# Two-layer typed graph attention with gated relational message passing

A Trainium2 kernel in raw Bass, and a series of changes to it. Each change is traced through the code, then its result is given.

The kernel first runs a table loop of 7 steps: TensorE fills PSUM banks job by job, ScalarE and VectorE share the copies out, and `sp` stores the results into `qtab` and `ktab`. The first layer then takes 28 rounds of 112 nodes and 2048 edges: Pool gathers key and value rows into `kv`, VectorE scores and weighs them, TensorE aggregates with one-hot matmuls, and ScalarE does the exponentials and many copies out of PSUM. Each round also normalises its nodes and stores `x1tab` and `mtab`, from which a second set of 28 rounds aggregates messages into `out`. Buffers such as `kv`, `idx`, `onehot` and `xb` have two slots chosen by the parity of the round. Every order between engines and DMAs comes from semaphores that only count upward and are compared with thresholds that are fixed or computed from the step or round number.

## The inputs

The reference program's inputs, by name, type and shape:

~~~text
x: float32 [3125, 256]
src: int32 [50000]
dst: int32 [50000]
edge_type_16: int32 [50000]
edge_type_5: int32 [50000]
edge_weight1: float32 [50000, 1]
node_type_3: int32 [3125]
L0_gnn_Wk: float32 [3, 256, 256]
L0_gnn_Wq: float32 [3, 256, 256]
L0_gnn_Wv: float32 [3, 256, 256]
L0_gnn_Ratt: float32 [5, 8, 32, 32]
L0_gnn_Rmsg: float32 [5, 8, 32, 32]
L0_gnn_pri: float32 [5, 8]
L0_gnn_Wa: float32 [3, 256, 256]
L0_gnn_skip: float32 [3]
L1_gnn_weight: float32 [16, 256, 256]
L1_gnn_gate_weight: float32 [16, 256, 1]
~~~

## The kernel

This version passes the check below. Parts that the changes do not touch are left out, as marked.

~~~python
from contextlib import ExitStack
import concourse.bass as bass
from concourse import mybir
F32 = mybir.dt.float32
I32 = mybir.dt.int32
ALU = mybir.AluOpType
ACT = mybir.ActivationFunctionType
AX = mybir.AxisListType
P = 128
C = 256
HALVES = C // P
H, D = 8, 32
NT, ET, RT = 3, 5, 16
N, E = 3125, 50000
NODES = 112
ROUNDS = -(-N // NODES)
NPAD = ROUNDS * NODES
U = 16
G, GU = 4, 4
ROUND_EDGES = P * U
EPAD = E + ROUND_EDGES
COUNT_COLS = -(-E // P)
FAR = 1 << 20
BIG = 1e30
ROW = 2 * C + H
SUPER = 4
STEPS = ROUNDS // SUPER
EPS = 1e-5
CHUNKS = RT // 2
LAST = ROUNDS // 2 - 1
STAGES = 2
FIELDS = 6
class Round:
    def __init__(self, eng, i, par):
        self.eng, self.i, self.par = eng, i, par
        self.number = 2 * i + par
        self.done = 2 * i + (par + 1)
        self.before = 2 * i + (par - 1)
        self.first = isinstance(i, int) and self.number == 0
        self.final = isinstance(i, int) and self.number == ROUNDS - 1
    def loads(self, n):
        return self.i * (16 * n) + 16 * n
    def stores_before(self):
        return self.i * 32 + 16 * self.par
    def last(self):
        return Round(self.eng, self.i, 0) if self.par else Round(self.eng, self.i - 1, 1)
    def next(self):
        return Round(self.eng, self.i, 1) if self.par == 0 else Round(self.eng, self.i + 1, 0)
def settle(eng, sem):
    eng.wait_ge(sem, 1)
def wait(eng, sem, value):
    if not (isinstance(value, int) and value <= 0):
        eng.wait_ge(sem, value)
def build(nc, x, nt_rows, rec, norm, dst_grid, Wk, Wq, Wv, Ratt, Rmsg, pri, Wa, skip, Wr, gate_w, out):
    ktab = nc.dram_tensor("kv_table", [NPAD * ET, 2 * C], F32).ap()
    qtab = nc.dram_tensor("query_table", [NPAD, C], F32).ap()
    x1tab = nc.dram_tensor("x1_table", [NPAD, C], F32).ap()
    mtab = nc.dram_tensor("message_table", [NPAD * RT, C], F32).ap()
# ... lines 59 to 61 left out
    with ctx:
        def sb(name, shape, dt=F32):
            return ctx.enter_context(nc.sbuf_tensor(name, shape, dt))
        def sem(name):
            return ctx.enter_context(nc.semaphore(name))
        def sems(name, n):
            return [sem(f"{name}{k}") for k in range(n)]
        arena = sb("arena", [P, 2 * U * ROW])
# ... lines 70 to 76 left out
        SN = SUPER * NODES
# ... lines 78 to 85 left out
        wa = sb("wa", [P, NT, HALVES, C])
        onehot = sb("onehot", [P, 2, U, NODES])
        xm = onehot[:, :, :, :].rearrange("p a b c -> p (a b c)")[:NODES, 0:NT * SUPER * C].rearrange(
            "p (t s c) -> p t s c", t=NT, s=SUPER)
        onehotT = sb("onehotT", [P, U, P])
        tstage = sb("tstage", [P, 2, ET, 2 * C])
        qstage = sb("qstage", [P, SUPER, C])
        recs = sb("recs", [P, ROUNDS, U, FIELDS], I32)
        norms = sb("norms", [P, ROUNDS, U])
        dstl = sb("dstl", [P, ROUNDS, U])
        edge_mask = sb("edge_mask", [P, ROUNDS, 2, U])
        reach = sb("reach", [P, ROUNDS, 2, U])
        cell = sb("cell", [P, 2, ROUNDS, U])
# ... lines 99 to 122 left out
        S = sb("S", [P, H, U])
        masks = sb("masks", [P, 2, H, U])
        FB = sb("FB", [P, 2, H, U])
# ... lines 126 to 146 left out
        bank = [ctx.enter_context(nc.psum_tensor(f"bank{k}", [P, 512], F32)) for k in range(8)]
# ... lines 148 to 154 left out
        cnt_summed, starts_ready, meta_ready, mask_ready = (sem(n) for n in (
            "cnt_summed", "starts_ready", "meta_ready", "mask_ready"))
        xm_ready, xm_used, t_filled, t_act, t_dve = (sem(n) for n in (
            "xm_ready", "xm_used", "t_filled", "t_act", "t_dve"))
        t_stored, q_stored = sems("t_stored", 2), sems("q_stored", 2)
        q_loaded, x_loaded = sems("q_loaded", 2), sems("x_loaded", 2)
        idx_ready, oh_ready = sems("idx_ready", 2), sem("oh_ready")
        kv_landed = [sems(f"kv_landed{p}_", G) for p in range(2)]
        ohT_filled, ohT_ready = sems("ohT_filled", G), sems("ohT_ready", G)
        qe_ready, qe_used = sems("qe_ready", U // 2), sems("qe_used", U // 2)
        prod, scored = sems("prod", G), sems("scored", G)
        masks_ready, scanned, carryT, carry_copied = (sem(n) for n in (
            "masks_ready", "scanned", "carryT", "carry_copied"))
# ... lines 168 to 175 left out
            "wa_done", "xs_ready", "z_ready", "st_ready", "mv_ready", "sd_ready", "rstd_ready", "x1_ready"))
        x1T_filled, x1T_ready, gate_psum, eg_ready, eg1_ready, gate_ready = (sem(n) for n in (
            "x1T_filled", "x1T_ready", "gate_psum", "eg_ready", "eg1_ready", "gate_ready"))
        m_filled, m_evac = sems("m_filled", CHUNKS), sems("m_evac", CHUNKS)
        m_stored = sems("m_stored", STAGES)
        x1_stored = sem("x1_stored")
        l_idx, l_oh0, l_oh, l_agg = sems("l_idx", 2), sem("l_oh0"), sem("l_oh"), sem("l_agg")
        l_landed = [sems(f"l_landed{p}_", G) for p in range(2)]
        l_x = sems("l_x", 2)
        l_z, l_st, l_mv, l_sd, l_rstd, l_y = (sem(n) for n in (
            "l_z", "l_st", "l_mv", "l_sd", "l_rstd", "l_y"))
        l_out = sem("l_out")
        block = ctx.enter_context(nc.Block())
        JOBS = ([("xT", t, h) for t in range(NT) for h in range(HALVES)]
                + [("kvT", k, h) for k in range(2) for h in range(HALVES)]
                + [("q", s) for s in range(SUPER)]
                + [("tab", s, q) for s in range(SUPER) for q in range(5)])
        NJ = len(JOBS)
        def on_act(k):
            return JOBS[k][0] in ("xT", "q") or (JOBS[k][0] == "tab" and (JOBS[k][1] + JOBS[k][2]) % 2 == 0)
        A_IDX, D_IDX = {}, {}
# ... lines 197 to 199 left out
        NA, ND = len(A_IDX), len(D_IDX)
        def rounds(eng, body):
            for par in range(2):
                body(Round(eng, 0, par))
            with eng.Fori(1, LAST) as i:
                for par in range(2):
                    body(Round(eng, i, par))
            for par in range(2):
                body(Round(eng, LAST, par))
        def table_part(eng, s, job, b):
            _, t, q = job
            st = tstage[:NODES, t % 2, :, :]
            wait(eng, t_stored[t % 2], s * 32 + 16 * (t // 2))
            if q < 4:
                return st[:, 0:4, q * P:(q + 1) * P], b[:NODES, :].rearrange("p (r n) -> p r n", r=4)
            return st[:, 4, :], b[:NODES, :]
        @block.sync
        def _(sp):
            sp.dma_start(grid_i, dst_grid).then_inc(ld_grid, 16)
            sp.dma_start(x_all, x.rearrange("(j p) c -> p j c", p=NODES)).then_inc(ld_x, 16)
            for k, w in enumerate((Wk, Wv, Wq)):
                sp.dma_start(w_in[k], w.rearrange("t (h p) n -> p t h n", p=P)).then_inc(ld_w, 16)
            sp.wait_ge(zeroed, 1)
            for k, r in enumerate((Ratt, Rmsg)):
                for h in range(H):
# ... lines 225 to 227 left out
            for h in range(H):
                q = D * (h % 4)
                sp.dma_start(pris[q:q + D, h // 4, :], pri[h:h + 1, :].to_broadcast([D, ET])).then_inc(ld_rel, 16)
            sp.wait_ge(starts_ready, 1)
            with sp.Fori(0, ROUNDS) as j:
                s = sp.value_load(starts[0:1, bass.ds(j, 1)], min_val=0, max_val=E)
                sp.dma_start(recs[:, bass.ds(j, 1), :, :].rearrange("p j u f -> p (j u f)"),
                             rec[bass.ds(s, ROUND_EDGES), :].rearrange("(p u) f -> p (u f)", p=P)).then_inc(ld_rec, 16)
                sp.dma_start(norms[:, bass.ds(j, 1), :].rearrange("p j u -> p (j u)"),
                             norm[bass.ds(s, ROUND_EDGES)].rearrange("(p u) -> p u", p=P)).then_inc(ld_rec, 16)
            with sp.Fori(0, STEPS) as s:
                for t in range(SUPER):
                    ks = [JOBS.index(("tab", t, q)) for q in range(5)]
                    sp.wait_ge(t_act, s * NA + max(A_IDX[k] for k in ks if k in A_IDX))
                    sp.dma_start(qtab[bass.ds(s * SN + t * NODES, NODES), :], qstage[:NODES, t, :]).then_inc(q_stored[t % 2], 16)
                    sp.wait_ge(t_dve, s * ND + max(D_IDX[k] for k in ks if k in D_IDX))
                    sp.dma_start(ktab_n[bass.ds(s * SN + t * NODES, NODES), :],
                                 tstage[:NODES, t % 2, :, :].rearrange("p r c -> p (r c)")).then_inc(t_stored[t % 2], 16)
            for k in range(2):
                sp.wait_ge(q_stored[k], 16 * ROUNDS // 2)
            def load(r):
                wait(sp, qe_used[U // 2 - 1], r.before)
                sp.dma_start(qb[:NODES, r.par, :], qtab[bass.ds(r.number * NODES, NODES), :]).then_inc(q_loaded[r.par], 16)
                wait(sp, xs_ready, r.before)
                sp.dma_start(xb[:NODES, r.par, :], x[bass.ds(r.number * NODES, NODES), :]).then_inc(x_loaded[r.par], 16)
            def store(f):
                sp.wait_ge(x1_ready, f.done)
                sp.dma_start(x1tab[bass.ds(f.number * NODES, NODES), :], x1[:NODES, f.par, :]).then_inc(x1_stored, 16)
                for b in range(STAGES):
                    sp.wait_ge(m_evac[(b + 1) * CHUNKS // STAGES - 1], f.done)
                    w = RT // STAGES * C
                    sp.dma_start(mtab_n[bass.ds(f.number * NODES, NODES), b * w:(b + 1) * w],
                                 mstage[:NODES, b, :, :].rearrange("p r c -> p (r c)")).then_inc(m_stored[b], 16)
            def l0(r):
                if not r.final:
                    load(r.next())
                if not r.first:
                    store(r.last())
# ... lines 266 to 268 left out
            sp.wait_ge(x1_stored, 16 * ROUNDS)
            def l1(r):
                wait(sp, l_z, r.before)
                sp.dma_start(xb[:NODES, r.par, :], x1tab[bass.ds(r.number * NODES, NODES), :]).then_inc(l_x[r.par], 16)
                if not r.first:
                    last(r.last())
            def last(f):
                sp.wait_ge(l_y, f.done)
                sp.dma_start(out[bass.ds(f.number * NODES, NODES), :], x1[:NODES, f.par, :]).then_inc(l_out, 16)
            rounds(sp, l1)
            last(Round(sp, LAST, 1))
            sp.wait_ge(l_out, 16 * ROUNDS)
        @block.gpsimd
        def _(pool):
            pool.memset(mstage[:, :, :, :], 0.0).then_inc(zeroed, 1)
            pool.memset(ident[:, :], 0.0).then_inc(pool_step, 1)
            pool.memset(ones[:, :], 1.0)
            pool.memset(eps[:, :], EPS)
            pool.memset(carry[:, 0, 0:1], -BIG)
            pool.memset(carry[:, 1, P:P + 1], -BIG)
            pool.memset(cell[:, :, :, :], 0.0).then_inc(pool_step, 1)
            pool.iota(iota_n[:, :], pattern=[[1, NODES]], base=0, channel_multiplier=0,
                      allow_small_or_imprecise_dtypes=True)
            pool.iota(base[:, :], pattern=[[NODES, ROUNDS]], base=0, channel_multiplier=0,
                      allow_small_or_imprecise_dtypes=True)
            pool.wait_ge(pool_step, 2)
            pool.memset(cell[:, 0, :, 0:1], 2 * BIG)
            pool.memset(cell[:, 1, :, U - 1:U], 2 * BIG)
            pool.affine_select(out=ident[:, :], in_=ident[:, :], compare_op=ALU.not_equal, fill=1.0,
                               base=0, pattern=[[-1, P]], channel_multiplier=1).then_inc(const_ready, 1)
            pool.dma_start(nt_i[:NODES, :], nt_rows).then_inc(ld_small, 16)
            pool.dma_start(skips[:, :], skip.rearrange("(a t) -> a t", a=1).to_broadcast([P, NT])).then_inc(ld_small, 16)
            pool.dma_start(gw[:, :, :], gate_w.rearrange("(h p) r -> p h r", p=P)).then_inc(ld_wr, 16)
            pool.dma_start(wa[:, :, :, :], Wa.rearrange("t (h p) n -> p t h n", p=P)).then_inc(ld_wr, 16)
            for h in range(HALVES):
                pool.dma_start(wr[:, h, :, :], Wr[:, h * P:(h + 1) * P, :].rearrange("r p n -> p r n")).then_inc(ld_wr, 16)
            for k in range(2):
                pool.wait_ge(t_stored[k], 16 * ROUNDS // 2)
            def gather(pair, table, width, indices, landed):
                for par in range(2):
                    settle(pool, const_ready)
                    pool.wait_ge(indices[par], pair)
                    for u in range(U):
                        pool.indirect_dma_start(kv[:, par, u, 0:width], None, table,
                                                bass.IndirectOffsetOnAxis(ap=idx[:, par, u:u + 1], axis=0)
                                                ).then_inc(landed[par][u // GU], 16)
            with pool.Fori(1, ROUNDS // 2 + 1) as pair:
                gather(pair, ktab, 2 * C, idx_ready, kv_landed)
            for b in range(STAGES):
                pool.wait_ge(m_stored[b], 16 * ROUNDS)
            pool.wait_ge(agg_done, ROUNDS)
            with pool.Fori(1, ROUNDS // 2 + 1) as pair:
                gather(pair, mtab, C, l_idx, l_landed)
        @block.tensor
        def _(pe):
            mm = nc.tensor.matmul
            pe.wait_ge(const_ready, 1)
            pe.wait_ge(counted, ROUNDS)
            mm(bank[0][0:1, 0:ROUNDS], ones[:, :], cnt[:, :], start=True, stop=True).then_inc(cnt_summed, 1)
            pe.wait_ge(starts_ready, 1)
            pe.wait_ge(ld_w, 48)
            pe.wait_ge(rel_ready, 2)
            with pe.Fori(0, STEPS) as s:
                wait(pe, t_act, s * NA)
                wait(pe, t_dve, s * ND)
                wait(pe, xm_ready, s + 1)
                for k, job in enumerate(JOBS):
                    b = bank[k % 8]
                    if k >= 8:
                        if on_act(k - 8):
                            pe.wait_ge(t_act, s * NA + A_IDX[k - 8])
                        else:
                            pe.wait_ge(t_dve, s * ND + D_IDX[k - 8])
                    if job[0] == "xT":
                        _, t, h = job
# ... lines 344 to 346 left out
                    elif job[0] == "kvT":
                        _, kk, ho = job
                        if (kk, ho) == (0, 0):
                            pe.wait_ge(t_act, s * NA + 6)
                        for n, (t, h) in enumerate((t, h) for t in range(NT) for h in range(HALVES)):
                            last = mm(b[:, 0:SN], w_in[kk][:, t, h, ho * P:(ho + 1) * P], xmT[:, t, h, :],
                                      start=(n == 0), stop=(n == 2 * NT - 1))
                            if (kk, ho, n) == (0, 0, 0):
                                last.then_inc(xm_used, 1)
                    elif job[0] == "q":
                        for n, (t, h) in enumerate((t, h) for t in range(NT) for h in range(HALVES)):
# ... lines 358 to 360 left out
                    else:
                        _, t, q = job
                        c = t * NODES
                        if (t, q) == (0, 0):
                            pe.wait_ge(t_dve, s * ND + 4)
                        if q < 4:
                            kk, h = q // 2, q % 2
                            last = mm(b[:NODES, 0:4 * P], kvT[:, kk, h, c:c + NODES], rel[:, kk, h, 0:4, :],
                                      start=True, stop=True)
                        else:
                            for kk in range(2):
                                for h in range(2):
                                    o = (2 * kk + h) * P
                                    last = mm(b[:NODES, o:o + P], kvT[:, kk, h, c:c + NODES], rel[:, kk, h, 4, :],
                                              start=True, stop=True)
                    last.then_inc(t_filled, 1)
            wait(pe, t_act, STEPS * NA)
            wait(pe, t_dve, STEPS * ND)
            pe.wait_ge(ld_wr, 64)
            def turn_onehot(r, g):
                if g == 0:
                    pe.wait_ge(oh_ready, r.done)
                if g:
                    pe.wait_ge(ohT_ready[g - 1], r.done)
                else:
                    wait(pe, ohT_ready[G - 1], r.number)
                for q in range(GU):
                    last = nc.tensor.transpose(b_ohT[:NODES, q * P:(q + 1) * P],
                                               onehot[:, r.par, g * GU + q, :], ident[:, :])
                last.then_inc(ohT_filled[g], 1)
            def hand_queries(r, g):
# ... lines 392 to 394 left out
                for pr in range(2 * g, 2 * g + 2):
                    if pr >= 2:
                        pe.wait_ge(qe_used[pr - 2], r.done)
                    else:
                        wait(pe, qe_used[U // 2 - 2 + pr], r.number)
                    for q in range(2):
                        last = mm(b_qe[pr % 2][:, q * C:(q + 1) * C], onehotT[:NODES, 2 * pr + q, :],
                                  qb[:NODES, r.par, :], start=True, stop=True)
                    last.then_inc(qe_ready[pr], 1)
            def turn_h(f):
                pe.wait_ge(hm_ready, f.done)
                for h in range(HALVES):
                    wait(pe, m_evac[CHUNKS - 2 + h], f.number)
                    for t in range(NT):
                        last = nc.tensor.transpose(b_m[h][:, t * NODES:(t + 1) * NODES],
                                                   hm[:NODES, t, h * P:(h + 1) * P], ident[:NODES, :NODES])
                    last.then_inc(hT_filled[h], 1)
            def project(f):
                for h in range(HALVES):
                    pe.wait_ge(hT_ready[h], f.done)
                for n, (h, t) in enumerate((h, t) for h in range(HALVES) for t in range(NT)):
                    last = mm(b_out[:NODES, 0:C], hmT[:, h, t, :], wa[:, t, h, :],
                              start=(n == 0), stop=(n == 2 * NT - 1))
                last.then_inc(wa_done, 1)
            def turn_x1(f):
                pe.wait_ge(x1_ready, f.done)
                for h in range(HALVES):
                    last = nc.tensor.transpose(b_tmp[:, h * NODES:(h + 1) * NODES],
                                               x1[:NODES, f.par, h * P:(h + 1) * P], ident[:NODES, :NODES])
                last.then_inc(x1T_filled, 1)
            def gates(f):
                pe.wait_ge(x1T_ready, f.done)
                for h in range(HALVES):
                    last = mm(b_out[:NODES, C:C + RT], x1T[:, h, :], gw[:, h, :], start=(h == 0), stop=(h == 1))
                last.then_inc(gate_psum, 1)
            def message(f, c):
                if c >= 2:
                    pe.wait_ge(m_evac[c - 2], f.done)
                for h in range(HALVES):
                    last = mm(b_m[c % 2][:NODES, :], x1T[:, h, :], wr[:, h, 2 * c:2 * c + 2, :],
                              start=(h == 0), stop=(h == 1))
                last.then_inc(m_filled[c], 1)
            def turn_carry(r):
                pe.wait_ge(scanned, r.done)
                pe.wait_ge(masks_ready, r.done)
                for k, a in enumerate((FB[:, 0, :, U - 1], gsum[:, 0, :], FB[:, 1, :, 0], gsum[:, 1, :])):
                    last = nc.tensor.transpose(b_tmp[:H, k * P:(k + 1) * P], a, ident[:, :])
                last.then_inc(carryT, 1)
            def turn_back(r):
                settle(pe, const_ready)
                pe.wait_ge(carried, r.done)
                nc.tensor.transpose(b_out[:, C + RT:C + RT + H], carry[:, 0, 0:P], ident[:H, :H])
                nc.tensor.transpose(b_out[:, C + RT + H:C + RT + 2 * H], carry[:, 1, 1:P + 1],
                                    ident[:H, :H]).then_inc(backT, 1)
            def aggregate(r, g):
                pe.wait_ge(weighted[g], r.done)
                if g == 0:
                    wait(pe, hN_ready, r.number)
                for u in range(g * GU, g * GU + GU):
                    last = mm(b_agg[:NODES, 0:C + H], onehot[:, r.par, u, :], kv[:, r.par, u, C:ROW],
                              start=(u == 0), stop=(u == U - 1))
                if g == G - 1:
                    last.then_inc(agg_done, 1)
            def prepare(r):
                turn_onehot(r, 0)
                turn_onehot(r, 1)
                hand_queries(r, 0)
            def l0(r):
                f = None if r.first else r.last()
                turn_onehot(r, 2)
                hand_queries(r, 1)
                if f:
                    turn_h(f)
                turn_onehot(r, 3)
                hand_queries(r, 2)
                if f:
                    project(f)
                hand_queries(r, 3)
                if f:
                    turn_x1(f)
                    gates(f)
                    message(f, 0)
                    message(f, 1)
                turn_carry(r)
                turn_back(r)
                if not r.final:
                    prepare(r.next())
                for g in range(G):
                    if f:
                        message(f, 2 + g)
                    aggregate(r, g)
                if f:
                    message(f, 6)
                    message(f, 7)
# ... lines 489 to 495 left out
            for c in range(CHUNKS):
                message(f, c)
            def l1(r):
                wait(pe, l_z, r.before)
                pe.wait_ge(l_oh, r.done)
                for u in range(U):
                    if u % GU == 0:
                        pe.wait_ge(l_landed[r.par][u // GU], r.loads(GU))
                    last = mm(bank[r.par][:NODES, 0:C], onehot[:, r.par, u, :], kv[:, r.par, u, 0:C],
                              start=(u == 0), stop=(u == U - 1))
                last.then_inc(l_agg, 1)
            wait(pe, qe_used[U // 2 - 1], ROUNDS)
            rounds(pe, l1)
        @block.scalar
        def _(act):
            a = nc.scalar.activation
            act.wait_ge(ld_small, 32)
            a(alpha[:, :], skips[:, :], ACT.Exp, scale=-1.0).then_inc(alpha_exp, 1)
            with act.Fori(0, STEPS) as s:
                for k, job in enumerate(JOBS):
                    if not on_act(k):
                        continue
                    act.wait_ge(t_filled, s * NJ + (k + 1))
                    b = bank[k % 8]
                    if job[0] == "xT":
                        o, i = xmT[:, job[1], job[2], :], b[:, 0:SN]
                    elif job[0] == "q":
                        t = job[1]
                        wait(act, q_stored[t % 2], s * 32)
                        o, i = qstage[:NODES, t, :], b[:NODES, 0:C]
                    else:
                        o, i = table_part(act, s, job, b)
                    a(o, i, ACT.Copy).then_inc(t_act, 1)
            def spread_masks(r):
                wait(act, backT, r.number)
                j = bass.ds(r.number, 1)
                a(masks[:, :, :, :], edge_mask[:, j, :, :].rearrange("p j k u -> p (j k) u").unsqueeze(2)
                  .broadcast_to([P, 2, H, U]), ACT.Copy)
                a(gsum[:, :, :], ends[:, j, :].rearrange("p j k -> p (j k)").unsqueeze(2)
                  .broadcast_to([P, 2, H]), ACT.Copy).then_inc(masks_ready, 1)
            def keep_onehotT(r, g):
                act.wait_ge(ohT_filled[g], r.done)
                a(onehotT[:NODES, g * GU:(g + 1) * GU, :], b_ohT[:NODES, :].rearrange("p (a b) -> p a b", a=GU),
                  ACT.Copy).then_inc(ohT_ready[g], 1)
            def keep_hT(f):
                for h in range(HALVES):
                    act.wait_ge(hT_filled[h], f.done)
                    a(hmT[:, h, :, :], b_m[h][:, 0:NT * NODES].rearrange("p (t n) -> p t n", t=NT),
                      ACT.Copy).then_inc(hT_ready[h], 1)
            def residual(f):
                act.wait_ge(x_loaded[f.par], f.loads(1))
                wait(act, z_ready, f.number)
                a(xs[:NODES, :], xb[:NODES, f.par, :], ACT.Copy,
                  scale=keep[:NODES, bass.ds(f.number, 1)]).then_inc(xs_ready, 1)
            def deviation(f):
                act.wait_ge(mv_ready, f.done)
                a(sd[:NODES, :], mv[:NODES, 1:2], ACT.Sqrt, bias=eps[:NODES, :]).then_inc(sd_ready, 1)
            def keep_x1T(f):
                act.wait_ge(x1T_filled, f.done)
                a(x1T[:, :, :], b_tmp[:, 0:C - 2 * (P - NODES)].rearrange("p (h n) -> p h n", h=HALVES),
                  ACT.Copy).then_inc(x1T_ready, 1)
                act.wait_ge(gate_psum, f.done)
                a(eg[:NODES, :], b_out[:NODES, C:C + RT], ACT.Exp, scale=-1.0).then_inc(eg_ready, 1)
            def keep_message(f, c):
                b = c * STAGES // CHUNKS
                if c == 0:
                    act.wait_ge(gate_ready, f.done)
                if c % (CHUNKS // STAGES) == 0:
                    wait(act, m_stored[b], f.stores_before())
# ... lines 565 to 570 left out
            def keep_carry(r):
                act.wait_ge(carryT, r.done)
                a(carry_in[:, :, :], b_tmp[:H, :].rearrange("p (k n) -> p k n", k=4), ACT.Copy).then_inc(carry_copied, 1)
            def exps(r):
                act.wait_ge(d_ready, r.done)
                a(kv[:, r.par, :, 2 * C:ROW], dd[:, :, :].rearrange("p h u -> p u h"), ACT.Exp).then_inc(ex_ready, 1)
            act.wait_ge(meta_ready, 1)
            act.wait_ge(mask_ready, 1)
            def prepare(r):
                keep_onehotT(r, 0)
                keep_onehotT(r, 1)
            def l0(r):
                f = None if r.first else r.last()
                spread_masks(r)
                keep_onehotT(r, 2)
                if f:
                    keep_hT(f)
                keep_onehotT(r, 3)
                if f:
                    residual(f)
                    deviation(f)
                    keep_x1T(f)
                    keep_message(f, 0)
                    keep_message(f, 1)
                keep_carry(r)
                exps(r)
                if not r.final:
                    prepare(r.next())
                if f:
                    for c in range(2, CHUNKS):
                        keep_message(f, c)
# ... lines 602 to 608 left out
            for c in range(CHUNKS):
                keep_message(f, c)
            def l1(f):
                act.wait_ge(l_mv, f.done)
                a(sd[:NODES, :], mv[:NODES, 1:2], ACT.Sqrt, bias=eps[:NODES, :]).then_inc(l_sd, 1)
            rounds(act, l1)
        @block.vector
        def _(dve):
            v = nc.vector
            dve.wait_ge(ld_grid, 16)
            v.tensor_copy(grid_f, grid_i).then_inc(grid_ready, 1)
            dve.wait_ge(grid_ready, 1)
            for j in range(ROUNDS):
                v.tensor_scalar(grid_o, grid_f, float(j * NODES), None, ALU.is_lt, ALU.add,
                                accum_out=cnt[:, j:j + 1]).then_inc(counted, 1)
                dve.wait_ge(counted, j + 1)
# ... lines 625 to 627 left out
            def link(ins):
                step[0] += 1
                ins.then_inc(meta_step, 1)
                dve.wait_ge(meta_step, step[0])
# ... lines 632 to 639 left out
            link(v.tensor_reduce(keep[:NODES, :], calpha[:NODES, :, :], AX.X, ALU.add))
            v.tensor_scalar(keep[:NODES, :], keep[:NODES, :], -1.0, 2.0, ALU.mult, ALU.add).then_inc(mask_ready, 1)
            dve.wait_ge(ld_rel, 24 * 16)
            for h in range(HALVES):
                v.scalar_tensor_tensor(rel[:, 0, h, :, :], rel[:, 0, h, :, :], float(D) ** -0.5,
                                       pris[:, h, :].unsqueeze(2).broadcast_to([P, ET, P]),
                                       ALU.mult, ALU.mult).then_inc(rel_ready, 1)
            dve.wait_ge(ld_x, 16)
            with dve.Fori(0, STEPS) as s:
                wait(dve, xm_used, s)
                for t in range(NT):
                    for q in range(SUPER):
                        j = bass.ds(s * SUPER + q, 1)
                        last = v.tensor_scalar(xm[:, t, q, :], x_all[:, j, :].rearrange("p j c -> p (j c)"),
                                               nmask[:NODES, j, t], None, ALU.mult)
                last.then_inc(xm_ready, 1)
                for k, job in enumerate(JOBS):
                    if on_act(k):
                        continue
                    dve.wait_ge(t_filled, s * NJ + (k + 1))
                    b = bank[k % 8]
                    if job[0] == "kvT":
                        o, i = kvT[:, job[1], job[2], :], b[:, 0:SN]
                    else:
                        o, i = table_part(dve, s, job, b)
                    v.tensor_copy(o, i).then_inc(t_dve, 1)
            dve.wait_ge(ld_rec, 32 * ROUNDS)
            dve.wait_ge(const_ready, 1)
            field = lambda k: recs[:, :, :, k]
            link(v.tensor_tensor(dstl[:, :, :], field(3), base[:, :].unsqueeze(2).broadcast_to([P, ROUNDS, U]), ALU.subtract))
# ... lines 670 to 681 left out
                else:
                    link(v.tensor_tensor_scan(tmp[1][:, ::-1], c[:, ::-1], tmp[0][:, ::-1], 0.0, ALU.add, ALU.min))
                link(v.tensor_copy(reach[:, :, k, :], tmp[1].rearrange("p (j u) -> p j u", u=U)))
            link(v.tensor_copy(ends[:, :, 0], reach[:, :, 0, U - 1]))
            v.tensor_copy(ends[:, :, 1], reach[:, :, 1, 0]).then_inc(meta_ready, 1)
            dve.wait_ge(meta_ready, 1)
            dve.wait_ge(t_filled, STEPS * NJ)
            def row_index(r, fields, types, signal):
                j = bass.ds(r.number, 1)
                f = lambda k: recs[:, j, :, k].rearrange("p j u -> p (j u)")
                v.scalar_tensor_tensor(idx[:, r.par, :], f(0), float(types), f(fields), ALU.mult, ALU.add).then_inc(signal[r.par], 1)
            def make_onehot(r, signal):
                d = dstl[:, bass.ds(r.number, 1), :].rearrange("p j u -> p (j u)").unsqueeze(2).broadcast_to([P, U, NODES])
                v.tensor_tensor(onehot[:, r.par, :, :], iota_n[:, :].unsqueeze(1).broadcast_to([P, U, NODES]), d,
                                ALU.is_equal).then_inc(signal, 1)
            def score(r, g):
                dve.wait_ge(kv_landed[r.par][g], r.loads(GU))
                for pr in range(2 * g, 2 * g + 2):
                    dve.wait_ge(qe_ready[pr], r.done)
                    k = kv[:, r.par, 2 * pr:2 * pr + 2, 0:C]
                    ins = v.tensor_tensor(k, k, b_qe[pr % 2][:, :].rearrange("p (a c) -> p a c", a=2), ALU.mult)
                    ins.then_inc(qe_used[pr], 1)
                dve.wait_ge(qe_used[2 * g], r.done)
                dve.wait_ge(qe_used[2 * g + 1], r.done)
                for u in range(g * GU, g * GU + GU, 4):
                    v.tensor_reduce(S[:, :, u:u + 4].rearrange("p h u -> p u h"),
                                    kv[:, r.par, u:u + 4, 0:C].rearrange("p u (h d) -> p u h d", h=H),
                                    AX.X, ALU.add).then_inc(scored[g], 1)
            def normalise(f):
                dve.wait_ge(agg_done, f.done)
                v.tensor_scalar_max(den[:NODES, :], b_agg[:NODES, C:C + H], 0.5).then_inc(den_ready, 1)
                dve.wait_ge(den_ready, f.done)
                v.reciprocal(rden[:NODES, :], den[:NODES, :]).then_inc(rden_ready, 1)
                dve.wait_ge(rden_ready, f.done)
                v.tensor_tensor(hN[:NODES, :].rearrange("p (h d) -> p h d", h=H),
                                b_agg[:NODES, 0:C].rearrange("p (h d) -> p h d", h=H),
                                rden[:NODES, :].unsqueeze(2).broadcast_to([NODES, H, D]), ALU.mult).then_inc(hN_ready, 1)
                dve.wait_ge(hN_ready, f.done)
                wait(dve, hT_filled[HALVES - 1], f.number)
                for t in range(NT):
                    last = v.tensor_scalar(hm[:NODES, t, :], hN[:NODES, :], calpha[:NODES, bass.ds(f.number, 1), t],
                                           None, ALU.mult)
                last.then_inc(hm_ready, 1)
            def stats(f):
                dve.wait_ge(wa_done, f.done)
                dve.wait_ge(xs_ready, f.done)
                v.tensor_tensor(z[:NODES, :], xs[:NODES, :], b_out[:NODES, 0:C], ALU.add).then_inc(z_ready, 1)
                dve.wait_ge(z_ready, f.done)
                v.bn_stats(st6[:NODES, :], z[:NODES, :]).then_inc(st_ready, 1)
                settle(dve, const_ready)
                dve.wait_ge(st_ready, f.done)
                v.bn_aggr(mv[:NODES, :], st6[:NODES, :]).then_inc(mv_ready, 1)
            def norm_rows(f):
                dve.wait_ge(sd_ready, f.done)
                v.reciprocal(rstd[:NODES, :], sd[:NODES, :]).then_inc(rstd_ready, 1)
                dve.wait_ge(rstd_ready, f.done)
                wait(dve, x1_stored, f.stores_before())
                v.tensor_scalar(x1[:NODES, f.par, :], z[:NODES, :], mv[:NODES, 0:1], rstd[:NODES, 0:1],
                                ALU.subtract, ALU.mult).then_inc(x1_ready, 1)
            def make_gates(f):
                dve.wait_ge(eg_ready, f.done)
                v.tensor_scalar_add(eg1[:NODES, :], eg[:NODES, :], 1.0).then_inc(eg1_ready, 1)
                dve.wait_ge(eg1_ready, f.done)
                wait(dve, m_evac[CHUNKS - 1], f.number)
                v.reciprocal(gate[:NODES, :], eg1[:NODES, :]).then_inc(gate_ready, 1)
            def softmax(r):
                for g in range(G):
                    dve.wait_ge(scored[g], r.done)
                dve.wait_ge(masks_ready, r.done)
                flat = lambda t: t.rearrange("p h u -> p (h u)")
                v.tensor_tensor_scan(flat(FB[:, 0, :, :]), flat(masks[:, 0, :, :]), flat(S[:, :, :]), -BIG, ALU.add, ALU.max)
                v.tensor_tensor_scan(flat(FB[:, 1, :, :])[:, ::-1], flat(masks[:, 1, :, :])[:, ::-1],
                                     flat(S[:, :, :])[:, ::-1], -BIG, ALU.add, ALU.max).then_inc(scanned, 1)
            def softmax_carry(r):
                dve.wait_ge(carry_copied, r.done)
                v.tensor_tensor_scan(carry[:, 0, 1:P + 1], carry_in[:, 1, :], carry_in[:, 0, :], -BIG, ALU.add, ALU.max)
                v.tensor_tensor_scan(carry[:, 1, 0:P][:, ::-1], carry_in[:, 3, :][:, ::-1], carry_in[:, 2, :][:, ::-1],
                                     -BIG, ALU.add, ALU.max).then_inc(carried, 1)
                dve.wait_ge(backT, r.done)
                pn = b_out[:, C + RT:C + RT + 2 * H].rearrange("p (k h) -> p k h", k=2).unsqueeze(3).broadcast_to([P, 2, H, U])
                re = reach[:, bass.ds(r.number, 1), :, :].rearrange("p j k u -> p (j k) u").unsqueeze(2).broadcast_to([P, 2, H, U])
                v.tensor_tensor(m2[:, :, :, :], pn, re, ALU.add).then_inc(m_a, 1)
                dve.wait_ge(m_a, r.done)
                v.tensor_tensor(m2[:, :, :, :], m2[:, :, :, :], FB[:, :, :, :], ALU.max).then_inc(m_b, 1)
# ... lines 766 to 769 left out
            def weigh(r):
                dve.wait_ge(ex_ready, r.done)
                for g in range(G):
                    u = slice(g * GU, g * GU + GU)
                    w = kv[:, r.par, u, C:2 * C].rearrange("p u (h d) -> p u h d", h=H)
                    e = kv[:, r.par, u, 2 * C:ROW].unsqueeze(3).broadcast_to([P, GU, H, D])
                    v.tensor_tensor(w, w, e, ALU.mult).then_inc(weighted[g], 1)
            def l0(r):
                f = None if r.first else r.last()
                score(r, 0)
                if f:
                    normalise(f)
                    if not r.final:
                        row_index(r.next(), 1, ET, idx_ready)
                score(r, 1)
                score(r, 2)
                if f:
                    stats(f)
                score(r, 3)
                if f:
                    norm_rows(f)
                softmax(r)
                if f:
                    make_gates(f)
                softmax_carry(r)
                wait(dve, agg_done, r.number)
                if not r.final:
                    make_onehot(r.next(), oh_ready)
                weigh(r)
# ... lines 799 to 807 left out
            def finish(f):
                wait(dve, l_y, f.number)
                dve.wait_ge(l_agg, f.done)
                dve.wait_ge(l_x[f.par], f.loads(1))
                v.scalar_tensor_tensor(z[:NODES, :], bank[f.par][:NODES, 0:C], 0.0, xb[:NODES, f.par, :],
                                       ALU.max, ALU.add).then_inc(l_z, 1)
                dve.wait_ge(l_z, f.done)
                v.bn_stats(st6[:NODES, :], z[:NODES, :]).then_inc(l_st, 1)
                settle(dve, const_ready)
                dve.wait_ge(l_st, f.done)
                v.bn_aggr(mv[:NODES, :], st6[:NODES, :]).then_inc(l_mv, 1)
                dve.wait_ge(l_sd, f.done)
                v.reciprocal(rstd[:NODES, :], sd[:NODES, :]).then_inc(l_rstd, 1)
                dve.wait_ge(l_rstd, f.done)
                wait(dve, l_out, f.stores_before())
                v.tensor_scalar(x1[:NODES, f.par, :], z[:NODES, :], mv[:NODES, 0:1], rstd[:NODES, 0:1],
                                ALU.subtract, ALU.mult).then_inc(l_y, 1)
            def l1(r):
                wait(dve, l_agg, r.before)
                make_onehot(r, l_oh0)
                dve.wait_ge(l_oh0, r.done)
                w = norms[:, bass.ds(r.number, 1), :].rearrange("p j u -> p (j u)").unsqueeze(2).broadcast_to([P, U, NODES])
                o = onehot[:, r.par, :, :]
                v.tensor_tensor(o, o, w, ALU.mult).then_inc(l_oh, 1)
                if not r.first:
                    finish(r.last())
                    if not r.final:
                        row_index(r.next(), 2, RT, l_idx)
# ... lines 836 to 840 left out
def kernel(**inputs):
# ... lines 842 to 872 left out
    for name, a in arrays.items():
        sent[f"in_{name}"] = np.ascontiguousarray(a)
        args[name] = nc.dram_tensor(f"in_{name}", a.shape, mybir.dt.from_np(a.dtype), kind="ExternalInput").ap()
    out = nc.dram_tensor("out", (NPAD, C), F32, kind="ExternalOutput").ap()
# ... lines 877 to 880 left out
~~~

## The check

Each version is built for the chip and then run in the instruction-level simulator with its race detector on. The run must end, and the outputs must be finite and agree with the reference within bounds. A version can fail by a data race (a PSUM bank conflict among them), a semaphore race, a deadlock, NaN or inf, wrong values, a read of memory that it has not written, or a refusal by the build. The simulator fills memory that was never written with NaN and refuses most reads of bytes that still belong to an earlier tile.

## Change 1, to the kernel above

~~~diff
--- before.py
+++ after.py
@@ -158,7 +158,7 @@
             "xm_ready", "xm_used", "t_filled", "t_act", "t_dve"))
         t_stored, q_stored = sems("t_stored", 2), sems("q_stored", 2)
         q_loaded, x_loaded = sems("q_loaded", 2), sems("x_loaded", 2)
-        idx_ready, oh_ready = sems("idx_ready", 2), sem("oh_ready")
+        idx_ready, oh_ready = sem("idx_ready"), sem("oh_ready")
         kv_landed = [sems(f"kv_landed{p}_", G) for p in range(2)]
         ohT_filled, ohT_ready = sems("ohT_filled", G), sems("ohT_ready", G)
         qe_ready, qe_used = sems("qe_ready", U // 2), sems("qe_used", U // 2)
@@ -179,7 +179,7 @@
         m_filled, m_evac = sems("m_filled", CHUNKS), sems("m_evac", CHUNKS)
         m_stored = sems("m_stored", STAGES)
         x1_stored = sem("x1_stored")
-        l_idx, l_oh0, l_oh, l_agg = sems("l_idx", 2), sem("l_oh0"), sem("l_oh"), sem("l_agg")
+        l_idx, l_oh0, l_oh, l_agg = sem("l_idx"), sem("l_oh0"), sem("l_oh"), sem("l_agg")
         l_landed = [sems(f"l_landed{p}_", G) for p in range(2)]
         l_x = sems("l_x", 2)
         l_z, l_st, l_mv, l_sd, l_rstd, l_y = (sem(n) for n in (
@@ -304,21 +304,25 @@
                 pool.dma_start(wr[:, h, :, :], Wr[:, h * P:(h + 1) * P, :].rearrange("r p n -> p r n")).then_inc(ld_wr, 16)
             for k in range(2):
                 pool.wait_ge(t_stored[k], 16 * ROUNDS // 2)
-            def gather(pair, table, width, indices, landed):
-                for par in range(2):
-                    settle(pool, const_ready)
-                    pool.wait_ge(indices[par], pair)
-                    for u in range(U):
-                        pool.indirect_dma_start(kv[:, par, u, 0:width], None, table,
-                                                bass.IndirectOffsetOnAxis(ap=idx[:, par, u:u + 1], axis=0)
-                                                ).then_inc(landed[par][u // GU], 16)
-            with pool.Fori(1, ROUNDS // 2 + 1) as pair:
-                gather(pair, ktab, 2 * C, idx_ready, kv_landed)
+            def l0(r):
+                settle(pool, const_ready)
+                pool.wait_ge(idx_ready, r.done)
+                for u in range(U):
+                    pool.indirect_dma_start(kv[:, r.par, u, 0:2 * C], None, ktab,
+                                            bass.IndirectOffsetOnAxis(ap=idx[:, r.par, u:u + 1], axis=0)
+                                            ).then_inc(kv_landed[r.par][u // GU], 16)
+            rounds(pool, l0)
             for b in range(STAGES):
                 pool.wait_ge(m_stored[b], 16 * ROUNDS)
             pool.wait_ge(agg_done, ROUNDS)
-            with pool.Fori(1, ROUNDS // 2 + 1) as pair:
-                gather(pair, mtab, C, l_idx, l_landed)
+            def l1(r):
+                settle(pool, const_ready)
+                pool.wait_ge(l_idx, r.done)
+                for u in range(U):
+                    pool.indirect_dma_start(kv[:, r.par, u, 0:C], None, mtab,
+                                            bass.IndirectOffsetOnAxis(ap=idx[:, r.par, u:u + 1], axis=0)
+                                            ).then_inc(l_landed[r.par][u // GU], 16)
+            rounds(pool, l1)
         @block.tensor
         def _(pe):
             mm = nc.tensor.matmul
@@ -689,7 +693,7 @@
             def row_index(r, fields, types, signal):
                 j = bass.ds(r.number, 1)
                 f = lambda k: recs[:, j, :, k].rearrange("p j u -> p (j u)")
-                v.scalar_tensor_tensor(idx[:, r.par, :], f(0), float(types), f(fields), ALU.mult, ALU.add).then_inc(signal[r.par], 1)
+                v.scalar_tensor_tensor(idx[:, r.par, :], f(0), float(types), f(fields), ALU.mult, ALU.add).then_inc(signal, 1)
             def make_onehot(r, signal):
                 d = dstl[:, bass.ds(r.number, 1), :].rearrange("p j u -> p (j u)").unsqueeze(2).broadcast_to([P, U, NODES])
                 v.tensor_tensor(onehot[:, r.par, :, :], iota_n[:, :].unsqueeze(1).broadcast_to([P, U, NODES]), d,
~~~

The paired `idx_ready` and `l_idx` semaphores each become a single one counted by `r.done`, and Pool's gathers run one round at a time through `rounds`. Two things are to be checked: whether `idx_ready` and `l_idx` reach `r.done` only once `row_index` has written `idx[:, r.par, :]` for that round, and whether `kv[:, r.par]` has been read by its previous user before the gather overwrites it.

VectorE alone issues `row_index`, its queue is strict FIFO, and each call adds one to `signal`. In `l0` the call `row_index(r.next(), 1, ET, idx_ready)` runs in rounds 1 to 26, so rounds 2 to 27 are counted in ascending order, and `l1` does the same with `l_idx`. Rounds 0 and 1 are counted earlier, because `score(r, 0)` of round 1 needs gathers that already required an index count for each parity. A count of `r.done`, the round number plus one, therefore includes round r's own write of `idx[:, r.par, :]`.

For round n + 1 the call stands behind `normalise(f)` with f = n - 1, which opens with `dve.wait_ge(agg_done, f.done)`. `agg_done` rides on the last matmul of `aggregate`, and matmuls complete in program order, so the slot's last reader is done. That matmul also waited for `weighted[g]`, behind VectorE's scoring. In the second layer the call follows `finish(f)` and its `dve.wait_ge(l_agg, f.done)`, and Pool enters that layer only after `agg_done` reaches 28.

Verdict: it passes the check.

Result: the version passed the check.

## Change 2, on top of change 1

~~~diff
--- before.py
+++ after.py
@@ -89,7 +89,7 @@
             "p (t s c) -> p t s c", t=NT, s=SUPER)
         onehotT = sb("onehotT", [P, U, P])
         tstage = sb("tstage", [P, 2, ET, 2 * C])
-        qstage = sb("qstage", [P, SUPER, C])
+        qstage = sb("qstage", [P, 2, C])
         recs = sb("recs", [P, ROUNDS, U, FIELDS], I32)
         norms = sb("norms", [P, ROUNDS, U])
         dstl = sb("dstl", [P, ROUNDS, U])
@@ -237,9 +237,13 @@
                              norm[bass.ds(s, ROUND_EDGES)].rearrange("(p u) -> p u", p=P)).then_inc(ld_rec, 16)
             with sp.Fori(0, STEPS) as s:
                 for t in range(SUPER):
+                    settle(sp, starts_ready)
+                    sp.wait_ge(t_act, s * NA + A_IDX[JOBS.index(("q", t))])
+                    sp.dma_start(qtab[bass.ds(s * SN + t * NODES, NODES), :], qstage[:NODES, t % 2, :]).then_inc(q_stored[t % 2], 16)
+                for t in range(SUPER):
+                    settle(sp, starts_ready)
                     ks = [JOBS.index(("tab", t, q)) for q in range(5)]
                     sp.wait_ge(t_act, s * NA + max(A_IDX[k] for k in ks if k in A_IDX))
-                    sp.dma_start(qtab[bass.ds(s * SN + t * NODES, NODES), :], qstage[:NODES, t, :]).then_inc(q_stored[t % 2], 16)
                     sp.wait_ge(t_dve, s * ND + max(D_IDX[k] for k in ks if k in D_IDX))
                     sp.dma_start(ktab_n[bass.ds(s * SN + t * NODES, NODES), :],
                                  tstage[:NODES, t % 2, :, :].rearrange("p r c -> p (r c)")).then_inc(t_stored[t % 2], 16)
@@ -307,6 +311,7 @@
             def l0(r):
                 settle(pool, const_ready)
                 pool.wait_ge(idx_ready, r.done)
+                wait(pool, agg_done, r.before)
                 for u in range(U):
                     pool.indirect_dma_start(kv[:, r.par, u, 0:2 * C], None, ktab,
                                             bass.IndirectOffsetOnAxis(ap=idx[:, r.par, u:u + 1], axis=0)
@@ -318,6 +323,7 @@
             def l1(r):
                 settle(pool, const_ready)
                 pool.wait_ge(l_idx, r.done)
+                wait(pool, l_agg, r.before)
                 for u in range(U):
                     pool.indirect_dma_start(kv[:, r.par, u, 0:C], None, mtab,
                                             bass.IndirectOffsetOnAxis(ap=idx[:, r.par, u:u + 1], axis=0)
@@ -525,8 +531,8 @@
                         o, i = xmT[:, job[1], job[2], :], b[:, 0:SN]
                     elif job[0] == "q":
                         t = job[1]
-                        wait(act, q_stored[t % 2], s * 32)
-                        o, i = qstage[:NODES, t, :], b[:NODES, 0:C]
+                        wait(act, q_stored[t % 2], s * 32 + 16 * (t // 2))
+                        o, i = qstage[:NODES, t % 2, :], b[:NODES, 0:C]
                     else:
                         o, i = table_part(act, s, job, b)
                     a(o, i, ACT.Copy).then_inc(t_act, 1)
@@ -783,8 +789,6 @@
                 score(r, 0)
                 if f:
                     normalise(f)
-                    if not r.final:
-                        row_index(r.next(), 1, ET, idx_ready)
                 score(r, 1)
                 score(r, 2)
                 if f:
@@ -792,6 +796,8 @@
                 score(r, 3)
                 if f:
                     norm_rows(f)
+                if not (isinstance(r.i, int) and r.i == LAST):
+                    row_index(Round(dve, r.i + 1, r.par), 1, ET, idx_ready)
                 softmax(r)
                 if f:
                     make_gates(f)
~~~

`qstage` shrinks to two slots with its stores issued first in each step, and the first layer's `row_index` runs two rounds ahead, with Pool's gathers also waiting on `agg_done` or `l_agg`. Two things are to be checked: whether `q_stored` shows a `qstage` slot's store landed before ScalarE refills it, and whether earlier accesses to `idx[:, r.par, :]` and `kv[:, r.par]` finish before each is rewritten.

ScalarE fills `qstage[:NODES, t % 2, :]` behind `wait(act, q_stored[t % 2], s * 32 + 16 * (t // 2))`. Each parity has two stores a step and each adds 16, so the threshold equals the count of all earlier stores from that slot. The slot's next store needs `t_act` from the very copy that is waiting, so one store per semaphore is in flight and the full count means it has landed. `sp` issues the four `qtab` stores ahead of the step's `ktab_n` stores, so the copy for t = 2 waits on a store that, within the step, needs only t = 0's copy.

`row_index` for round n + 2 runs in round n behind all four `score` calls. Each waits for `kv_landed[r.par][g]`, so the 16 gathers that read `idx[:, r.par, :]` have landed. The call now precedes `weigh`, and Pool's `wait(pool, agg_done, r.before)` guards `kv` instead: for round n + 2 it asks for n + 1, reached by round n's last aggregate matmul, itself behind `weighted`. In `l1`, `l_agg` at the same value covers round n's matmuls on `kv`.

Verdict: it passes the check.

Result: the version passed the check.

## Change 3, to the kernel above

~~~diff
--- before.py
+++ after.py
@@ -209,12 +209,15 @@
         def table_part(eng, s, job, b):
             _, t, q = job
             st = tstage[:NODES, t % 2, :, :]
-            wait(eng, t_stored[t % 2], s * 32 + 16 * (t // 2))
+            eng.wait_ge(t_stored[t % 2], s * 32 + 16 * (t // 2))
             if q < 4:
                 return st[:, 0:4, q * P:(q + 1) * P], b[:NODES, :].rearrange("p (r n) -> p r n", r=4)
             return st[:, 4, :], b[:NODES, :]
         @block.sync
         def _(sp):
+            for k in range(2):
+                sp.sem_inc(t_stored[k], 32)
+                sp.sem_inc(q_stored[k], 32)
             sp.dma_start(grid_i, dst_grid).then_inc(ld_grid, 16)
             sp.dma_start(x_all, x.rearrange("(j p) c -> p j c", p=NODES)).then_inc(ld_x, 16)
             for k, w in enumerate((Wk, Wv, Wq)):
@@ -235,16 +238,16 @@
                              rec[bass.ds(s, ROUND_EDGES), :].rearrange("(p u) f -> p (u f)", p=P)).then_inc(ld_rec, 16)
                 sp.dma_start(norms[:, bass.ds(j, 1), :].rearrange("p j u -> p (j u)"),
                              norm[bass.ds(s, ROUND_EDGES)].rearrange("(p u) -> p u", p=P)).then_inc(ld_rec, 16)
-            with sp.Fori(0, STEPS) as s:
+            with sp.Fori(1, STEPS + 1) as s:
                 for t in range(SUPER):
                     ks = [JOBS.index(("tab", t, q)) for q in range(5)]
                     sp.wait_ge(t_act, s * NA + max(A_IDX[k] for k in ks if k in A_IDX))
-                    sp.dma_start(qtab[bass.ds(s * SN + t * NODES, NODES), :], qstage[:NODES, t, :]).then_inc(q_stored[t % 2], 16)
+                    sp.dma_start(qtab[bass.ds(s * SN + (t - SUPER) * NODES, NODES), :], qstage[:NODES, t, :]).then_inc(q_stored[t % 2], 16)
                     sp.wait_ge(t_dve, s * ND + max(D_IDX[k] for k in ks if k in D_IDX))
-                    sp.dma_start(ktab_n[bass.ds(s * SN + t * NODES, NODES), :],
+                    sp.dma_start(ktab_n[bass.ds(s * SN + (t - SUPER) * NODES, NODES), :],
                                  tstage[:NODES, t % 2, :, :].rearrange("p r c -> p (r c)")).then_inc(t_stored[t % 2], 16)
             for k in range(2):
-                sp.wait_ge(q_stored[k], 16 * ROUNDS // 2)
+                sp.wait_ge(q_stored[k], 16 * (ROUNDS // 2 + 2))
             def load(r):
                 wait(sp, qe_used[U // 2 - 1], r.before)
                 sp.dma_start(qb[:NODES, r.par, :], qtab[bass.ds(r.number * NODES, NODES), :]).then_inc(q_loaded[r.par], 16)
@@ -303,7 +306,7 @@
             for h in range(HALVES):
                 pool.dma_start(wr[:, h, :, :], Wr[:, h * P:(h + 1) * P, :].rearrange("r p n -> p r n")).then_inc(ld_wr, 16)
             for k in range(2):
-                pool.wait_ge(t_stored[k], 16 * ROUNDS // 2)
+                pool.wait_ge(t_stored[k], 16 * (ROUNDS // 2 + 2))
             def gather(pair, table, width, indices, landed):
                 for par in range(2):
                     settle(pool, const_ready)
@@ -322,16 +325,18 @@
         @block.tensor
         def _(pe):
             mm = nc.tensor.matmul
+            pe.sem_inc(t_filled, NJ)
+            pe.sem_inc(xm_used, 1)
             pe.wait_ge(const_ready, 1)
             pe.wait_ge(counted, ROUNDS)
             mm(bank[0][0:1, 0:ROUNDS], ones[:, :], cnt[:, :], start=True, stop=True).then_inc(cnt_summed, 1)
             pe.wait_ge(starts_ready, 1)
             pe.wait_ge(ld_w, 48)
             pe.wait_ge(rel_ready, 2)
-            with pe.Fori(0, STEPS) as s:
-                wait(pe, t_act, s * NA)
-                wait(pe, t_dve, s * ND)
-                wait(pe, xm_ready, s + 1)
+            with pe.Fori(1, STEPS + 1) as s:
+                pe.wait_ge(t_act, s * NA)
+                pe.wait_ge(t_dve, s * ND)
+                pe.wait_ge(xm_ready, s)
                 for k, job in enumerate(JOBS):
                     b = bank[k % 8]
                     if k >= 8:
@@ -374,8 +379,8 @@
                                     last = mm(b[:NODES, o:o + P], kvT[:, kk, h, c:c + NODES], rel[:, kk, h, 4, :],
                                               start=True, stop=True)
                     last.then_inc(t_filled, 1)
-            wait(pe, t_act, STEPS * NA)
-            wait(pe, t_dve, STEPS * ND)
+            pe.wait_ge(t_act, (STEPS + 1) * NA)
+            pe.wait_ge(t_dve, (STEPS + 1) * ND)
             pe.wait_ge(ld_wr, 64)
             def turn_onehot(r, g):
                 if g == 0:
@@ -509,9 +514,10 @@
         @block.scalar
         def _(act):
             a = nc.scalar.activation
+            act.sem_inc(t_act, NA)
             act.wait_ge(ld_small, 32)
             a(alpha[:, :], skips[:, :], ACT.Exp, scale=-1.0).then_inc(alpha_exp, 1)
-            with act.Fori(0, STEPS) as s:
+            with act.Fori(1, STEPS + 1) as s:
                 for k, job in enumerate(JOBS):
                     if not on_act(k):
                         continue
@@ -521,7 +527,7 @@
                         o, i = xmT[:, job[1], job[2], :], b[:, 0:SN]
                     elif job[0] == "q":
                         t = job[1]
-                        wait(act, q_stored[t % 2], s * 32)
+                        act.wait_ge(q_stored[t % 2], s * 32)
                         o, i = qstage[:NODES, t, :], b[:NODES, 0:C]
                     else:
                         o, i = table_part(act, s, job, b)
@@ -615,6 +621,7 @@
         @block.vector
         def _(dve):
             v = nc.vector
+            dve.sem_inc(t_dve, ND)
             dve.wait_ge(ld_grid, 16)
             v.tensor_copy(grid_f, grid_i).then_inc(grid_ready, 1)
             dve.wait_ge(grid_ready, 1)
@@ -645,11 +652,11 @@
                                        pris[:, h, :].unsqueeze(2).broadcast_to([P, ET, P]),
                                        ALU.mult, ALU.mult).then_inc(rel_ready, 1)
             dve.wait_ge(ld_x, 16)
-            with dve.Fori(0, STEPS) as s:
-                wait(dve, xm_used, s)
+            with dve.Fori(1, STEPS + 1) as s:
+                dve.wait_ge(xm_used, s)
                 for t in range(NT):
                     for q in range(SUPER):
-                        j = bass.ds(s * SUPER + q, 1)
+                        j = bass.ds(s * SUPER + (q - SUPER), 1)
                         last = v.tensor_scalar(xm[:, t, q, :], x_all[:, j, :].rearrange("p j c -> p (j c)"),
                                                nmask[:NODES, j, t], None, ALU.mult)
                 last.then_inc(xm_ready, 1)
@@ -685,7 +692,7 @@
             link(v.tensor_copy(ends[:, :, 0], reach[:, :, 0, U - 1]))
             v.tensor_copy(ends[:, :, 1], reach[:, :, 1, 0]).then_inc(meta_ready, 1)
             dve.wait_ge(meta_ready, 1)
-            dve.wait_ge(t_filled, STEPS * NJ)
+            dve.wait_ge(t_filled, (STEPS + 1) * NJ)
             def row_index(r, fields, types, signal):
                 j = bass.ds(r.number, 1)
                 f = lambda k: recs[:, j, :, k].rearrange("p j u -> p (j u)")
~~~

The table loops count from 1 instead of 0, and `t_stored`, `q_stored`, `t_filled`, `xm_used`, `t_act` and `t_dve` are raised beforehand by one step's worth. Two things are to be checked: whether every wait on a raised semaphore has a threshold that includes its initial increment, and whether the slices of `qtab`, `ktab_n` and `x_all` still address the same rows in each step.

At the head of its program each engine raises what its own side produces: `sp` adds 32 to each `t_stored` and `q_stored`, TensorE adds 34 to `t_filled` and 1 to `xm_used`, ScalarE adds 20 to `t_act`, VectorE adds 14 to `t_dve`. No wait precedes a raise. In the loops s is one larger than before, so `s * 32`, `s * NJ + (k + 1)`, `s * NA`, `s * ND` and the wait for s on `xm_used` each grow by exactly the raise. Behind the loops, `16 * (ROUNDS // 2 + 2)` is 256, or 32 plus 14 stores of 16; `(STEPS + 1)` times NA, ND and NJ gives 160, 112 and 272, each the raise plus seven steps. `xm_ready` is not raised, and its threshold stays at 1 to 7.

`SN` is 448, four times 112. The row start `s * SN + (t - SUPER) * NODES` gives 0 for s = 1, t = 0 and 3024 for s = 7, t = 3, the last 112 of 3136 rows, for both tables. In `x_all` and `nmask`, `s * SUPER + (q - SUPER)` runs from 0 to 27.

Verdict: it passes the check.

Result: the version passed the check.

## Change 4, on top of change 3

~~~diff
--- before.py
+++ after.py
@@ -306,7 +306,7 @@
             for h in range(HALVES):
                 pool.dma_start(wr[:, h, :, :], Wr[:, h * P:(h + 1) * P, :].rearrange("r p n -> p r n")).then_inc(ld_wr, 16)
             for k in range(2):
-                pool.wait_ge(t_stored[k], 16 * (ROUNDS // 2 + 2))
+                pool.wait_ge(t_stored[k], 16 * ROUNDS // 2)
             def gather(pair, table, width, indices, landed):
                 for par in range(2):
                     settle(pool, const_ready)
~~~

Pool's threshold on `t_stored` before the first gathers becomes `16 * ROUNDS // 2`, while `sp` still raises each `t_stored` by 32 at the start. Two things are to be checked: whether this threshold implies that every store into `ktab_n` has landed, and whether the `idx_ready` wait in `gather` orders the reads of `ktab` after any store that the threshold does not cover.

`sp` raises each `t_stored` by 32 and each of its 14 stores per parity adds 16, so the full count is 32 + 224 = 256. `16 * ROUNDS // 2` is 224, which is reached with 192 from stores, that is 12 of them. On `t_stored[1]` the stores of the seventh step for t = 1 and t = 3 lie beyond the threshold.

`gather` also waits for `idx_ready`, which `row_index` posts on VectorE. `row_index` is defined behind VectorE's table loop, so its calls inherit the waits of `table_part`; the highest on `t_stored[1]` is 7 * 32 + 16 * (3 // 2) = 240. That covers the store for t = 1 but not the one for t = 3, and the wait on `t_filled` counts TensorE's jobs, not stores. The store of `ktab_n` rows 3024 to 3135 can thus be in flight while Pool's first `indirect_dma_start` reads `ktab` at any row the indices name. The two use different queues, and the Trainium skill, in "DMA: Bandwidth & Descriptors", leaves only the completion semaphore to order them, so this read races with that store.

Verdict: it fails with a data race.

Result: the version failed with a data race.

~~~text
RaceCondition: Single-core race (core 0)
READ(kv_table) without proper synchronization with prior op WRITE(kv_table) that updates t_stored1 to 256, but this READ only waited on t_stored1 >= 240. Both are SDMA packets (numbered per (queue, engine) ring, over the whole run, in the order their producers registered them): prior is packets on HWDGE queue of SP (qSPDynamicHW) engines 0,1,2,3,4,5,6,7,8,9,10,11,12,13,14,15 (#140 on engine 0); current is packet #6 on SWDGE queue 0 (qPoolDynamic) engine 2: different DMA queues, and nothing but a waited semaphore orders packets across queues. Remedy: wait the earlier DMA's semaphore before issu [cut]
[cut]
~~~

## Change 5, on top of change 2

~~~diff
--- before.py
+++ after.py
@@ -237,11 +237,9 @@
                              norm[bass.ds(s, ROUND_EDGES)].rearrange("(p u) -> p u", p=P)).then_inc(ld_rec, 16)
             with sp.Fori(0, STEPS) as s:
                 for t in range(SUPER):
-                    settle(sp, starts_ready)
                     sp.wait_ge(t_act, s * NA + A_IDX[JOBS.index(("q", t))])
                     sp.dma_start(qtab[bass.ds(s * SN + t * NODES, NODES), :], qstage[:NODES, t % 2, :]).then_inc(q_stored[t % 2], 16)
                 for t in range(SUPER):
-                    settle(sp, starts_ready)
                     ks = [JOBS.index(("tab", t, q)) for q in range(5)]
                     sp.wait_ge(t_act, s * NA + max(A_IDX[k] for k in ks if k in A_IDX))
                     sp.wait_ge(t_dve, s * ND + max(D_IDX[k] for k in ks if k in D_IDX))
~~~

Both `settle(sp, starts_ready)` calls are removed from the table-store loops of the sync engine, leaving the `t_act` and `t_dve` waits. Two things are to be checked: whether the earlier `sp.wait_ge(starts_ready, 1)` gives everything that the repeated waits gave inside the `Fori`, and whether the remaining waits keep each `dma_start` behind the copies that fill its slot of `qstage` or `tstage`.

`sp.wait_ge(starts_ready, 1)` stands in `sp`'s own program ahead of the loop that loads `recs` and `norms`, and that loop is ahead of the table stores. `settle(sp, starts_ready)` is `eng.wait_ge(sem, 1)`, the same semaphore at the same threshold. `sp` cannot enter the table loop without having seen that count, and `then_inc` only raises it, so the eight repeated waits of each step were met on arrival and ordered nothing further.

ScalarE adds one to `t_act` as each copy completes, in `JOBS` order. The `qtab` store still waits for `s * NA + A_IDX[JOBS.index(("q", t))]`, the index by which TensorE also knows that a job's bank has been read. The `ktab_n` store waits for both engines: for even t ScalarE makes parts 0, 2, 4 and VectorE parts 1, 3, for odd t the reverse, and `max` picks each engine's last part on a FIFO queue. Before a refill, `q_stored` and `t_stored` are awaited at `s * 32 + 16 * (t // 2)`, all earlier stores of the slot. Each store thus reads exactly the copies meant for it.

Verdict: it passes the check.

Result: the version passed the check.
